# A change to a kernel

A Trainium2 kernel in raw Bass. Each change is traced through the code before it is run; then its result is given, and at the end why.

## The inputs

From the reference program:

~~~python
kernel_name = 'mk_prb_d1_jaxref_r8_e1c778'
~~~

The reference program's inputs, by name, type and shape:

~~~text
L0_attn_x: float32 [1, 1024, 256]
L0_attn_Wq: float32 [256, 256]
L0_attn_Wk: float32 [256, 256]
L0_attn_Wv: float32 [256, 256]
L0_attn_Wg: float32 [256, 16]
L0_attn_bg: float32 [16]
L0_attn_Wo: float32 [256, 256]
L0_attn_bo: float32 [256]
L0_ffn_W_q: float32 [256, 128]
L0_ffn_keys: float32 [2, 64, 64]
L0_ffn_down_embed: float32 [512, 256]
L0_ffn_up_embed: float32 [512, 256]
L0_ffn_gate_w: float32 [256, 1024]
L0_ffn_up_w: float32 [256, 1024]
L0_ffn_down_w: float32 [1024, 256]
~~~

## The kernel

This version passes the check below. Parts that the changes do not touch are left out, as marked.

~~~python
from contextlib import ExitStack
import concourse.bass as bass
from concourse import mybir
F32 = mybir.dt.float32
F32R = mybir.dt.float32r
BF16 = mybir.dt.bfloat16
U32 = mybir.dt.uint32
ALU = mybir.AluOpType
ACT = mybir.ActivationFunctionType
AX = mybir.AxisListType
P = 128
N_TOK = 1024
HID = 256
KC = HID // P
NT = N_TOK // P
NG = NT
HEADS = 16
D = HID // HEADS
HG = 2
HPG = HEADS // HG
PAIRS = HEADS // 2
PW = 3 * D
TILE = 32
INTER = 1024
MC = INTER // P
NEXP = 512
EC = NEXP // P
NKEY = 64
TOPK = 8
NXI = NEXP // NKEY
EPS_DEN = 1e-6
EPS_LN = 1e-5
BETA_MIN, BETA_MAX = 0.8, 0.9995
MARK = -3.0e38
HALVES = 2
HT = N_TOK // HALVES
GPH = NG // HALVES
CPH = NT // HALVES
RANKED = 2
SPREAD = 32.0
HI, LO = 0, 1
PASSES = ((HI, HI), (HI, LO), (LO, HI))
FRONT = 4
START, PERIOD = 3, 7
def main_order():
    order = []
    for half in range(HALVES):
# ... lines 48 to 57 left out
def place_order(order):
    places = []
    for kind, i in order:
        if kind == "fin0":
            places += [("pT", i), ("fin", i)] if i % GPH == 0 else [("fin", i)]
        elif kind == "fin1":
            places += [("pT", i + 1)] if i % GPH < GPH - 1 else []
        elif kind != "fin2":
            places.append((kind, i))
    return places
ORDER = main_order()
PLACES = place_order(ORDER)
PLACE_OF = {what: n for n, what in enumerate(PLACES)}
CONST_PARTS = [("ident", P), ("xno", NXI * TOPK), ("chunkcol", NT), ("parity", 2), ("key32", NKEY), ("rank1", TOPK), ("causal", P),
               ("headblock", P), ("cos", NT * D), ("sin", NT * D), ("headrows", HG * P)]
def const_columns():
    at, out = 0, {}
    for name, n in CONST_PARTS:
        out[name] = (at, at + n)
        at += n
    return out, at
def build(nc, x, w_qk, w_vr, w_gu, w_de, w_down, w_ue, w_o, bg, bo, consts, out):
# ... lines 80 to 83 left out
    with ExitStack() as ctx:
        def sb(name, shape, dt=F32):
            return ctx.enter_context(nc.sbuf_tensor(name, shape, dt))
        def sem(name):
            return ctx.enter_context(nc.semaphore(name))
        bank = [ctx.enter_context(nc.psum_tensor(f"bank{i}", [P, 512], F32)) for i in range(8)]
# ... lines 90 to 96 left out
        yT = sb("yT", [P, HG, HT])
# ... lines 98 to 100 left out
        ROPES = 2
        ropeA = sb("ropeA", [P, ROPES, 2 * HID])
        def q_masked(c):
            return ring[:, c % 2, 0:2 * HG * P].rearrange("p (u o n) -> p u o n", u=HG, o=2)
        def q_plain(c):
            return ring[:, c % 2, 2 * HG * P:3 * HG * P].rearrange("p (u n) -> p u n", u=HG)
        def k_plain(c):
            return ring[:, c % 2, 3 * HG * P:4 * HG * P].rearrange("p (u n) -> p u n", u=HG)
        coef = sb("coef", [P, 2, EC, P])
# ... lines 110 to 113 left out
        state = sb("state", [P, HG, P])
# ... lines 115 to 119 left out
        WQK, WVG, WQR, KEYS = range(4)
        EARLY = ((KC, 2 * HID), (KC, HID + HEADS), (KC, P), (2, 2 * NKEY))
        N_EARLY = sum(k * n for k, n in EARLY)
        early = sb("early", [P, N_EARLY])
        early_p = sb("early_p", [P, 2, N_EARLY - 4 * NKEY], F32R)
        sc = early[:, 0:2048].rearrange("p (s b n) -> p s b n", s=2, b=2)
        def early_at(i):
            return sum(k * n for k, n in EARLY[:i])
        def early_w(i, part=None):
            k, n = EARLY[i]
            t = early if part is None else early_p[:, part]
            return t[:, early_at(i):early_at(i + 1)].rearrange("p (k n) -> p k n", k=k)
# ... lines 132 to 134 left out
        def stage(w):
            return (prob2[:, w] if w < 2 else mid2[:, w - 2]).rearrange("p (k n) -> p k n", k=KC)
        sil = sb("sil", [P, 2, HT])
        phi = sb("phi", [P, NT, 2 * HID])
# ... lines 139 to 167 left out
        upd = sb("upd", [P, HG, P])
        zt = sb("zt", [P, 2, HID])
# ... lines 170 to 173 left out
        enddec = sb("enddec", [P, HG, NT])
        den = sb("den", [P, HEADS])
        qscale = sb("qscale", [P, 2, HEADS])
        def con(name):
            a, b = cols[name]
            return cst[:, a:b] if b <= n_kept else recur[:, a - n_kept:b - n_kept]
        ident = con("ident")
        names = """x0_in x1_in x2_in x3_in ident_in rope_in kept_in headrows_in qk_in vr_in gu0_in gu1_in gu2_in gu3_in de_in down_in
            bg_in bo_in ue_in wo_in x_again0 x_again1 x_again2 x_again3 v_zero ones_ready stat_ready aggr_ready std_in
            std_ready rstd_ready xn_ready xnT_done xnT_hi xnT_lo qk_w_hi qk_w_lo vr_w_hi vr_w_lo gu_hi gu0_lo gu1_lo gu2_lo gu3_lo
            qr_done qrT_ready route_done route_ready z_ready zb_ready zexp_ready zden_ready zrec_ready beta_ready
            betaT_done decT_ready dec_done dec_ready rdec_ready endcol_ready enddec_done enddec_ready qk_done v_done v_ready
            ropeAB_ready rot_ready feat_in phi_ready kp_ready deT_hi deT_lo top_ready topi_ready xi_ready yi_ready pair_ready
            pair8_ready marked_ready chosen_ready pexp_ready tdif_ready etop_ready wdif_ready xw_exp yw_exp psel_ready rowcount_ready
            rowsum_ready total_ready rtotal_ready ymatch_ready yrank_ready xmatch_ready xmatchc_ready xcount_ready beyond_ready
            beyond1_ready xw_ready prob0_ready prob1_ready prob2_ready prob_ready zc_done zt_ready qz_ready densum_ready den_ready
            qscale_ready qs_ready tr_done k_ready qp_ready qm_ready s_done sc_ready u_done upd_ready state_ready y_done yT_ready
            gate_done up_done silu_ready mlp_ready h_done h_ready pT_done coef_ready fin_done xb_ready fin_ready
            out_done""".split()
        S = {n: sem(n) for n in names}
        block = ctx.enter_context(nc.Block())
        def group_cols(g, within=N_TOK):
            T, j = divmod(g % (2 * within // (2 * P)), 2)
            return slice(T * 2 * P + j, (T + 1) * 2 * P - 1 + j, 2)
        def steps(n):
            return [(c, n - START - PERIOD * c) for c in range(NT) if 0 <= n - START - PERIOD * c <= 8]
        def place(kind, i):
            return bank[PLACE_OF[kind, i] % 3]
        def wait_place_free(eng, kind, i):
            n = PLACE_OF[kind, i]
# ... lines 204 to 218 left out
            elif was == "pT":
                eng.wait_ge(S["coef_ready"], j + 1)
            else:
                eng.wait_ge(S["fin_ready"], j + 1)
        def gate_up(w, part):
            at = (w // 2) * 2 * HID
            return (gate_p, up_p)[w % 2][:, part, :, at:at + 2 * HID]
        def split_weights(eng, ops, w):
            eng.wait_ge(S["gu_hi"], w + 1)
            ops.tensor_tensor(gate_up(w, LO), stage(w), gate_up(w, HI).bitcast(F32), ALU.subtract).then_inc(S[f"gu{w}_lo"], 1)
        @block.sync
        def _(sp):
            def x_in(T):
                sp.dma_start(x_sb[:, 2 * T:2 * T + 2, :].rearrange("p j d -> p (j d)"), x_g[:, T, :]).then_inc(S[f"x{T}_in"], 16)
            def gate_up_in(w):
                sp.dma_start(stage(w), w_gu[:, w, :].rearrange("p (k n) -> p k n", k=KC)).then_inc(S[f"gu{w}_in"], 16)
# ... lines 235 to 252 left out
            for T in range(NG // 2):
                sp.wait_ge(S["u_done"], T + 1)
                sp.dma_start(phi[:, T, :], x_g[:, T, :]).then_inc(S[f"x_again{T}"], 16)
            for T in range(NG // 2):
                sp.wait_ge(S["fin_ready"], 2 * T + 2)
                sp.dma_start(out_g[:, T, :], phi[:, T, :]).then_inc(S["out_done"], 16)
            sp.wait_ge(S["out_done"], 16 * (NG // 2))
        @block.gpsimd
        def _(pool):
# ... lines 262 to 268 left out
            def weights_lo():
                pool.wait_ge(S["vr_w_hi"], 1)
                at = slice(early_at(WVG), early_at(KEYS))
                g.tensor_tensor(early_p[:, LO, at], early[:, at], early_p[:, HI, at].bitcast(F32), ALU.subtract).then_inc(S["vr_w_lo"], 1)
            def rotate(t):
                pool.wait_ge(S["ropeAB_ready"], 2 * t + 2)
                a, b = (z.rearrange("p (h s d) -> p h s d", s=2, d=D // 2) for z in (ropeA[:, t % ROPES], phi[:, t]))
                for s in range(2):
                    g.tensor_tensor(a[:, :, s, :], a[:, :, s, :], b[:, :, 1 - s, :], ALU.add).then_inc(S["rot_ready"], 1)
            def key_scale(t):
                pool.wait_ge(S["phi_ready"], t + 1)
                pool.wait_ge(S["rdec_ready"], 1)
                kk = phi[:, t, HID:2 * HID].rearrange("p (h d) -> p h d", d=D)
                g.tensor_tensor(kk, kk, rdec[:, t].unsqueeze(2).broadcast_to([P, HEADS, D]), ALU.mult).then_inc(S["kp_ready"], 1)
            def query_dot(c):
                pool.wait_ge(S["zt_ready"], c + 1)
                if c >= 1:
                    pool.wait_ge(S["densum_ready"], c)
                g.tensor_tensor(qz[:], phi[:, c, 0:HID], zt[:, c % 2], ALU.mult).then_inc(S["qz_ready"], 1)
            def query_scale(c):
                pool.wait_ge(S["qscale_ready"], c + 1)
                pool.wait_ge(S["qz_ready"], c + 1)
                qq = phi[:, c, 0:HID].rearrange("p (h d) -> p h d", d=D)
                g.tensor_tensor(qq, qq, qscale[:, c % 2].unsqueeze(2).broadcast_to([P, HEADS, D]), ALU.mult).then_inc(S["qs_ready"], 1)
            def pair_sums():
                for side in range(2):
                    pool.wait_ge(S["top_ready"], NG * side + NG)
                g.tensor_tensor(pair.rearrange("p g (a b) -> p g a b", b=TOPK),
                                top[:, 0].unsqueeze(3).broadcast_to([P, NG, TOPK, TOPK]),
                                top[:, 1].unsqueeze(2).broadcast_to([P, NG, TOPK, TOPK]), ALU.add).then_inc(S["pair_ready"], 1)
            def weight_exponents():
                for side in range(2):
                    pool.wait_ge(S["top_ready"], NG * side + NG)
                g.tensor_tensor(etop[:], top, top[:, :, :, 0:1].broadcast_to([P, 2, NG, TOPK]), ALU.subtract).then_inc(S["tdif_ready"], 1)
                g.tensor_tensor(xw[:], route[:, 0, :, 0:NXI], top[:, 0, :, 0:1].broadcast_to([P, NG, NXI]), ALU.subtract).then_inc(S["wdif_ready"], 1)
                g.tensor_tensor(yw[:], route[:, 1], top[:, 1, :, 0:1].broadcast_to([P, NG, NKEY]), ALU.subtract).then_inc(S["wdif_ready"], 1)
            def weigh_pairs():
                pool.wait_ge(S["etop_ready"], 1)
                pool.wait_ge(S["marked_ready"], NG)
                g.tensor_tensor(pair.rearrange("p g (a b) -> p g a b", b=TOPK),
                                etop[:, 0].unsqueeze(3).broadcast_to([P, NG, TOPK, TOPK]),
                                etop[:, 1].unsqueeze(2).broadcast_to([P, NG, TOPK, TOPK]), ALU.mult).then_inc(S["pexp_ready"], 1)
                pool.wait_ge(S["chosen_ready"], 1)
                pool.wait_ge(S["pexp_ready"], 1)
                g.tensor_tensor(pair, pair, chosen, ALU.mult).then_inc(S["psel_ready"], 1)
            def count_x():
                pool.wait_ge(S["xmatch_ready"], 1)
                pool.wait_ge(S["rowcount_ready"], 1)
                g.tensor_tensor(xmatch, xmatch, rowcount[:].unsqueeze(2).broadcast_to([P, NG, NXI, TOPK]), ALU.mult).then_inc(S["xmatchc_ready"], 1)
            def scale_xw():
                pool.wait_ge(S["xw_exp"], 1)
                pool.wait_ge(S["rtotal_ready"], 1)
                g.tensor_tensor(xw[:], xw[:], rtotal[:].unsqueeze(2).broadcast_to([P, NG, NXI]), ALU.mult).then_inc(S["xw_ready"], 1)
            def probabilities(q):
                b = q % GPH
                pool.wait_ge(S["prob0_ready"], q + 1)
                pool.wait_ge(S["yw_exp"], 1)
                g.tensor_tensor(prob[:, b], prob[:, b], yw[:, q].unsqueeze(1).broadcast_to([P, NXI, NKEY]), ALU.mult).then_inc(S["prob1_ready"], 1)
                pool.wait_ge(S["prob1_ready"], q + 1)
                pool.wait_ge(S["xw_ready"], 1)
                g.tensor_tensor(prob[:, b], prob[:, b], xw[:, q].unsqueeze(2).broadcast_to([P, NXI, NKEY]), ALU.mult).then_inc(S["prob2_ready"], 1)
                pool.wait_ge(S["prob2_ready"], q + 1)
                pool.wait_ge(S["beyond1_ready"], 2)
                g.tensor_tensor(prob[:, b, NXI - 1, NKEY - 1:NKEY], prob[:, b, NXI - 1, NKEY - 1:NKEY], beyond1[:, q:q + 1], ALU.add).then_inc(S["prob_ready"], 1)
            def add_bias(T):
                pool.wait_ge(S[f"x_again{T}"], 16)
                pool.wait_ge(S["bo_in"], 16)
                g.tensor_tensor(fin[:, 2 * T:2 * T + 2], fin[:, 2 * T:2 * T + 2], bo_sb[:].unsqueeze(1).broadcast_to([P, 2, HID]), ALU.add).then_inc(S["xb_ready"], 1)
# ... lines 337 to 347 left out
            for n, (kind, i) in enumerate(ORDER):
                for c, step in steps(n):
                    if step == 1:
                        query_dot(c)
                    if step == 2:
                        query_scale(c)
                    if step == 3 and 2 <= c + 1 < NT:
                        key_scale(c + 1)
                if kind == "qk":
# ... lines 357 to 370 left out
        def _(act):
            a = nc.scalar
            def root(T):
                act.wait_ge(S["std_in"], T + 1)
                a.activation(std[:, 2 * T:2 * T + 2], std[:, 2 * T:2 * T + 2], ACT.Sqrt).then_inc(S["std_ready"], 1)
            def early_hi(first, last, when, event):
                act.wait_ge(S[when], 16)
                at = slice(early_at(first), early_at(last))
                a.activation(early_p[:, HI, at], early[:, at], ACT.Copy).then_inc(S[event], 1)
            def xnT_hi(g):
                act.wait_ge(S["xnT_done"], g + 1)
                a.activation(xnT[:, HI, :, group_cols(g)], bank[g % 3][:, 0:2 * P].rearrange("p (k n) -> p k n", k=KC), ACT.Copy).then_inc(S["xnT_hi"], 1)
            def copy_queries(half):
                act.wait_ge(S["qr_done"], half + 1)
                a.activation(qrT[:, half * 512:half * 512 + 512], bank[half][:], ACT.Copy).then_inc(S["qrT_ready"], 1)
            def copy_route(half):
                act.wait_ge(S["route_done"], half + 1)
                a.activation(route[:, half].rearrange("p g n -> p (g n)"), bank[3 + half][:], ACT.Copy).then_inc(S["route_ready"], 1)
            def copy_v(t):
                act.wait_ge(S["v_done"], t + 1)
                b = bank[6 + t % 2]
                a.activation(vpad[:, t].rearrange("p r (s d) -> p r s d", d=D)[:, :, 0:3:2, :],
                             b[:, 0:HID].rearrange("p (r s d) -> p r s d", s=2, d=D), ACT.Copy).then_inc(S["v_ready"], 1)
                a.activation(beta[:, t * HEADS:(t + 1) * HEADS], b[:, HID:HID + HEADS], ACT.Copy).then_inc(S["z_ready"], 1)
            def weights_hi(w):
                act.wait_ge(S[f"gu{w}_in"], 16)
                a.activation(gate_up(w, HI), stage(w), ACT.Copy).then_inc(S["gu_hi"], 1)
            def deT_hi():
                act.wait_ge(S["de_in"], 16)
                a.activation(deT[:, HI], de_sb, ACT.Copy).then_inc(S["deT_hi"], 1)
            def features(t):
                act.wait_ge(S["rot_ready"], 2 * t + 2)
                a.activation(phi[:, t], ropeA[:, t % ROPES], ACT.Relu).then_inc(S["feat_in"], 1)
                a.activation(ropeA[:, t % ROPES], ropeA[:, t % ROPES], ACT.Exp).then_inc(S["feat_in"], 1)
            def silu(u):
                act.wait_ge(S["gate_done"], u + 1)
                if u >= 2:
                    act.wait_ge(S["mlp_ready"], u - 1)
                a.activation(sil[:, u % 2], place("gate", u)[:], ACT.Silu).then_inc(S["silu_ready"], 1)
            def copy_heads(c):
                act.wait_ge(S["tr_done"], c + 1)
                if c >= 2:
                    act.wait_ge(S["y_done"], c - 1)
                kq = bank[5][:].rearrange("p (w u n) -> p w u n", w=2, u=HG)
                a.activation(k_plain(c), kq[:, 1], ACT.Copy).then_inc(S["k_ready"], 1)
                for o in range(2):
                    a.activation(q_masked(c)[:, :, o, :], kq[:, 0], ACT.Copy, scale=con("parity")[:, o:o + 1]).then_inc(S["qm_ready"], 1)
                a.activation(q_plain(c), kq[:, 0], ACT.Copy).then_inc(S["qp_ready"], 1)
            def copy_y(c):
                act.wait_ge(S["y_done"], c + 1)
                if c >= CPH:
                    act.wait_ge(S["fin_done"], 2 * ((c - CPH) // 2) + 2)
                at = (c % CPH) * P
                a.activation(yT[:, :, at:at + P], bank[7][:, 0:HID].rearrange("p (u n) -> p u n", u=HG), ACT.Copy).then_inc(S["yT_ready"], 1)
            def expert_silu(v):
                act.wait_ge(S["h_done"], v + 1)
                if v == 0:
                    act.wait_ge(S["rowsum_ready"], 1)
                    act.wait_ge(S["xcount_ready"], 1)
                if v == EC:
                    act.wait_ge(S["coef_ready"], GPH)
                a.activation(hT[:, v % EC, :], place("h", v)[:], ACT.Silu).then_inc(S["h_ready"], 1)
            root(0)
            root(1)
            xnT_hi(0)
            xnT_hi(1)
            early_hi(WQK, WVG, "qk_in", "qk_w_hi")
            xnT_hi(2)
            xnT_hi(3)
            early_hi(WVG, KEYS, "vr_in", "vr_w_hi")
            root(2)
            root(3)
            xnT_hi(4)
            xnT_hi(5)
            weights_hi(0)
            xnT_hi(6)
            xnT_hi(7)
            weights_hi(1)
            features(0)
            act.wait_ge(S["v_zero"], 1)
            for t in range(4):
                copy_v(t)
            features(1)
            for t in range(4, NT):
                copy_v(t)
            weights_hi(2)
# ... lines 457 to 465 left out
            act.wait_ge(S["dec_done"], 1)
            a.activation(dec[:].rearrange("p t h -> p (t h)"), bank[5][:, 0:P], ACT.Copy).then_inc(S["dec_ready"], 1)
            act.wait_ge(S["tdif_ready"], 1)
            a.activation(etop[:], etop[:], ACT.Exp).then_inc(S["etop_ready"], 1)
# ... lines 470 to 472 left out
            for n, (kind, i) in enumerate(ORDER):
                if kind == "gate":
                    silu(i)
                if kind == "h":
                    expert_silu(i)
                for c, step in steps(n):
                    if step == 3:
                        copy_heads(c)
                    if step == 7:
                        copy_y(c)
                if n == 8:
# ... lines 484 to 487 left out
        def _(pe):
            t_ = nc.tensor
            def product(out_, pairs_):
                n = len(pairs_) * len(PASSES)
                i = 0
                for lhs, rhs in pairs_:
                    for a, b in PASSES:
                        mm = t_.matmul(out_, lhs(a), rhs(b), start=i == 0, stop=i == n - 1)
                        i += 1
                return mm
            def transpose_xn(g):
                pe.wait_ge(S["xn_ready"], g + 1)
                if g >= 3:
                    pe.wait_ge(S["xnT_lo"], g - 2)
                for k in range(KC):
                    mm = t_.transpose(bank[g % 3][:, k * P:(k + 1) * P], xn[:, g % 2, k * P:(k + 1) * P], ident)
                mm.then_inc(S["xnT_done"], 1)
            def queries(half):
                pe.wait_ge(S["vr_w_lo"], 1)
                pe.wait_ge(S["xnT_lo"], NG)
                product(bank[half][:], [(lambda s, k=k: early_w(WQR, s)[:, k, :], lambda s, k=k: xnT[:, s, k, half * 512:half * 512 + 512])
                                        for k in range(KC)]).then_inc(S["qr_done"], 1)
            def routing(half):
                pe.wait_ge(S["qrT_ready"], half + 1)
                pe.wait_ge(S["ropeAB_ready"], 2 * FRONT)
                for i in range(4):
                    c = (4 * half + i) * P
                    mm = t_.matmul(bank[3 + half][:, i * P:(i + 1) * P], qrT[:, c:c + P], early_w(KEYS)[:, half, :], start=True, stop=True)
                mm.then_inc(S["route_done"], 1)
            def v_and_z(t):
                if t == 0:
                    pe.wait_ge(S["vr_w_lo"], 1)
                if t % 2 == 0:
                    pe.wait_ge(S["xnT_lo"], t + 2)
                if t >= 2:
                    pe.wait_ge(S["z_ready"], t - 1)
                product(bank[6 + t % 2][:, 0:HID + HEADS], [(lambda s, k=k: xnT[:, s, k, t * P:(t + 1) * P], lambda s, k=k: early_w(WVG, s)[:, k, :])
                                                            for k in range(KC)]).then_inc(S["v_done"], 1)
            def queries_keys(t):
                if t < FRONT:
                    o = bank[3 + t % 3]
                    if t == 0:
                        pe.wait_ge(S["qk_w_lo"], 1)
                    if t % 2 == 0:
                        pe.wait_ge(S["xnT_lo"], t + 2)
                    if t >= 3:
                        pe.wait_ge(S["ropeAB_ready"], 2 * (t - 2))
                else:
                    o = place("qk", t)
                    wait_place_free(pe, "qk", t)
                product(o[:], [(lambda s, k=k: xnT[:, s, k, t * P:(t + 1) * P], lambda s, k=k: early_w(WQK, s)[:, k, :])
                               for k in range(KC)]).then_inc(S["qk_done"], 1)
            def beta_transpose():
                pe.wait_ge(S["ropeAB_ready"], 2 * FRONT)
                pe.wait_ge(S["beta_ready"], 1)
                t_.transpose(bank[5][:, 0:P], beta, ident).then_inc(S["betaT_done"], 1)
            def decay_transpose():
                pe.wait_ge(S["decT_ready"], 1)
                t_.transpose(bank[5][:, 0:P], decT, ident).then_inc(S["dec_done"], 1)
                pe.wait_ge(S["endcol_ready"], 1)
                pe.wait_ge(S["headrows_in"], 16)
                pe.wait_ge(S["z_ready"], NT)
                for hg in range(HG):
                    mm = t_.matmul(bank[7][:, hg * NT:(hg + 1) * NT], headrows[:, hg * P:(hg + 1) * P], endcol[:], start=True, stop=True)
                mm.then_inc(S["enddec_done"], 1)
            def gate_or_up(kind, u):
                w_p, first, event = (gate_p, 0, "gate_done") if kind == "gate" else (up_p, 1, "up_done")
                m, half = u % MC, u // MC
                if half == 0 and m % 4 == 0:
                    pe.wait_ge(S[f"gu{first + 2 * (m // 4)}_lo"], 1)
                wait_place_free(pe, kind, u)
                product(place(kind, u)[:], [(lambda s, k=k: w_p[:, s, k, m * P:(m + 1) * P], lambda s, k=k: xnT[:, s, k, half * HT:(half + 1) * HT])
                                            for k in range(KC)]).then_inc(S[event], 1)
            def down_embed_products(v):
                e, half = v % EC, v // EC
                if v == 0:
                    pe.wait_ge(S["deT_lo"], 1)
                wait_place_free(pe, "h", v)
                product(place("h", v)[:], [(lambda s, k=k: deT[:, s, k, e * P:(e + 1) * P], lambda s, k=k: xnT[:, s, k, half * HT:(half + 1) * HT])
                                           for k in range(KC)]).then_inc(S["h_done"], 1)
            def denominators(c):
                pe.wait_ge(S["kp_ready"], c + 1)
                if c == 0:
                    pe.wait_ge(S["kept_in"], 16)
                    pe.wait_ge(S["z_ready"], NT)
                else:
                    pe.wait_ge(S["upd_ready"], 2 * c)
                zb = bank[6][:, 0:HID]
                mm = t_.matmul(zb, con("causal"), phi[:, c, HID:2 * HID], start=True, stop=c == 0)
                if c >= 1:
                    pe.wait_ge(S["zt_ready"], c)
                    mm = t_.matmul(zb, ident[:, P - 1:P].broadcast_to([P, P]), zt[:, (c - 1) % 2], start=False, stop=True)
                mm.then_inc(S["zc_done"], 1)
            def head_transposes(c):
                pe.wait_ge(S["qs_ready"], c + 1)
                if c == 0:
                    pe.wait_ge(S["dec_ready"], 1)
                else:
                    pe.wait_ge(S["qp_ready"], c)
                for i in range(2 * HG):
                    mm = t_.transpose(bank[5][:, i * P:(i + 1) * P], phi[:, c, i * P:(i + 1) * P], ident)
                mm.then_inc(S["tr_done"], 1)
            def scores(c, half):
                pe.wait_ge(S["k_ready"], c + 1)
                pe.wait_ge(S["qm_ready"], 2 * c + 2)
                n = 2 * c + half
                if n >= 1:
                    pe.wait_ge(S["sc_ready"], 2 * n)
                else:
                    pe.wait_ge(S["route_ready"], 2)
                for u in range(HG):
                    for b in range(2):
                        at = slice(TILE * (2 * half + b), TILE * (2 * half + b) + TILE)
                        mm = t_.matmul(bank[3 + b][:, u * 2 * P:(u + 1) * 2 * P], k_plain(c)[at, u, :],
                                       q_masked(c)[at, u, :, :].rearrange("p o n -> p (o n)"), start=True, stop=True)
                        if u == HG - 1:
                            mm.then_inc(S["s_done"], 1)
            def chunk_update(c):
                if c == 0:
                    pe.wait_ge(S["v_ready"], NT)
                pe.wait_ge(S["zt_ready"], c + 1)
                for hg in range(HG):
                    mm = t_.matmul(bank[6][:, hg * P:(hg + 1) * P], phi[:, c, HID + hg * P:HID + (hg + 1) * P],
                                   vpad[:, c, 4 * hg:4 * hg + 4, :].rearrange("p r (s d) -> p r s d", d=D)[:, :, 0:3:2, :], start=True, stop=True)
                mm.then_inc(S["u_done"], 1)
            def outputs(c):
                pe.wait_ge(S["sc_ready"], 4 * c + 4)
                if c == 0:
                    pe.wait_ge(S["enddec_ready"], 1)
                else:
                    pe.wait_ge(S["yT_ready"], c)
                    pe.wait_ge(S["state_ready"], 2 * c)
                    pe.wait_ge(S["qp_ready"], c + 1)
                    for u in range(HG):
                        t_.matmul(bank[7][:, u * P:(u + 1) * P], state[:, u, :], q_plain(c)[:, u, :], start=u == 0, stop=False, skip_group_check=True)
                for u in range(HG):
                    for o in range(2):
                        for tile in range(4):
                            at = (2 * u + o) * P
                            mm = t_.matmul(bank[7][TILE * tile:TILE * tile + TILE, u * P:(u + 1) * P],
                                           vpad[:, c, 4 * u + tile, o * D:o * D + TILE], sc[:, tile // 2, tile % 2, at:at + P],
                                           start=c == 0 and u == 0 and o == 0, stop=u == HG - 1 and o == 1, skip_group_check=True)
                mm.then_inc(S["y_done"], 1)
            def prob_transposes(g):
                wait_place_free(pe, "pT", g)
                pe.wait_ge(S["prob_ready"], g + 1)
                for e in range(EC):
                    mm = t_.transpose(place("pT", g)[:, e * P:(e + 1) * P], prob[:, g % GPH, 2 * e:2 * e + 2, :].rearrange("p i j -> p (i j)"), ident)
                mm.then_inc(S["pT_done"], 1)
            def down_products(g, part):
                o = place("fin", g)[:, 0:HID]
                if part == 0:
                    if g % GPH == 0:
                        prob_transposes(g)
                    wait_place_free(pe, "fin", g)
                    pe.wait_ge(S["mlp_ready"], (g // GPH + 1) * MC)
                    if g == 0:
                        pe.wait_ge(S["down_in"], 16)
                for m in range(4 * part, 4 * part + 4):
                    t_.matmul(o, mid[:, m, group_cols(g, HT)], down[:, m, :], start=m == 0, stop=False)
                if part == 1 and g % GPH < GPH - 1:
                    prob_transposes(g + 1)
            def last_products(g):
                o = place("fin", g)[:, 0:HID]
                if g == 0:
                    pe.wait_ge(S["wo_in"], 16)
                    pe.wait_ge(S["ue_in"], 16)
                pe.wait_ge(S["yT_ready"], 2 * (g // 2) + 2)
                for k in range(HG):
                    t_.matmul(o, yT[:, k, group_cols(g, HT)], wo[:, k, :], start=False, stop=False)
                pe.wait_ge(S["coef_ready"], g + 1)
                for e in range(EC):
                    mm = t_.matmul(o, coef[:, g % 2, e, :], ue[:, e, :], start=False, stop=e == EC - 1)
                mm.then_inc(S["fin_done"], 1)
            pe.wait_ge(S["ident_in"], 16)
            for g in range(4):
# ... lines 664 to 673 left out
            queries_keys(3)
            for t in range(2, NT):
                v_and_z(t)
            queries(0)
            queries(1)
            routing(0)
            routing(1)
            beta_transpose()
            for n, (kind, i) in enumerate(ORDER):
                if kind in ("gate", "up"):
                    gate_or_up(kind, i)
                elif kind == "h":
                    down_embed_products(i)
                elif kind == "qk":
                    queries_keys(i)
                elif kind == "fin2":
                    last_products(i)
                else:
                    down_products(i, 0 if kind == "fin0" else 1)
                if n == 0:
                    decay_transpose()
                for c, step in steps(n):
                    if step == 0:
                        denominators(c)
                    if step == 3:
                        head_transposes(c)
                    if step == 5:
                        scores(c, 0)
                        if c < NT - 1:
                            chunk_update(c)
                    if step == 6:
                        scores(c, 1)
                    if step == 7:
                        outputs(c)
        @block.vector
        def _(dve):
            v = nc.vector
            def statistics(T):
                dve.wait_ge(S[f"x{T}_in"], 16)
                for g in (2 * T, 2 * T + 1):
                    v.bn_stats(stats[:, g, :], x_sb[:, g, :]).then_inc(S["stat_ready"], 1)
                for g in (2 * T, 2 * T + 1):
                    dve.wait_ge(S["stat_ready"], g + 1)
                    v.bn_aggr(mv[:, g, :], stats[:, g, :]).then_inc(S["aggr_ready"], 1)
                dve.wait_ge(S["aggr_ready"], 2 * T + 2)
                v.tensor_scalar(std[:, 2 * T:2 * T + 2], mv[:, 2 * T:2 * T + 2, 1], EPS_LN, None, ALU.add).then_inc(S["std_in"], 1)
            def xnT_lo(g):
                dve.wait_ge(S["xnT_hi"], g + 1)
                gc = group_cols(g)
                v.tensor_tensor(xnT[:, LO, :, gc], bank[g % 3][:, 0:2 * P].rearrange("p (k n) -> p k n", k=KC), xnT[:, HI, :, gc].bitcast(F32),
                                ALU.subtract).then_inc(S["xnT_lo"], 1)
            def rope(t):
                dve.wait_ge(S["qk_done"], t + 1)
                if t == 0:
                    dve.wait_ge(S["rope_in"], 16)
                o = bank[3 + t % 3] if t < FRONT else place("qk", t)
                if t >= ROPES:
                    dve.wait_ge(S["phi_ready"], t - ROPES + 1)
                b = o[:].rearrange("p (h d) -> p h d", d=D)
                for z, w in ((ropeA[:, t % ROPES], "cos"), (phi[:, t], "sin")):
                    v.tensor_tensor(z.rearrange("p (h d) -> p h d", d=D), b,
                                    con(w)[:, t * D:(t + 1) * D].unsqueeze(1).broadcast_to([P, 2 * HEADS, D]), ALU.mult).then_inc(S["ropeAB_ready"], 1)
            def feature(t):
                dve.wait_ge(S["feat_in"], 2 * t + 2)
                v.scalar_tensor_tensor(phi[:, t, :], ropeA[:, t % ROPES], 1.0, phi[:, t], ALU.min, ALU.add).then_inc(S["phi_ready"], 1)
            def gate_bias():
                dve.wait_ge(S["z_ready"], NT)
                dve.wait_ge(S["bg_in"], 16)
                b3 = beta.rearrange("p (t h) -> p t h", h=HEADS)
                v.tensor_tensor(b3, b3, bg_sb[:].unsqueeze(1).broadcast_to([P, NT, HEADS]), ALU.add).then_inc(S["zb_ready"], 1)
            def gate_decay():
                dve.wait_ge(S["zexp_ready"], 1)
                v.tensor_scalar(beta, beta, 1.0, None, ALU.add).then_inc(S["zden_ready"], 1)
                dve.wait_ge(S["zden_ready"], 1)
                v.reciprocal(beta, beta).then_inc(S["zrec_ready"], 1)
                dve.wait_ge(S["zrec_ready"], 1)
                v.tensor_scalar(beta, beta, BETA_MIN, BETA_MAX, ALU.max, ALU.min).then_inc(S["beta_ready"], 1)
            def scan_decay():
                dve.wait_ge(S["betaT_done"], 1)
                dve.wait_ge(S["ones_ready"], 1)
                v.tensor_tensor_scan(decT, bank[5][:, 0:P], ones, 1.0, ALU.mult, ALU.min).then_inc(S["decT_ready"], 1)
                dve.wait_ge(S["decT_ready"], 1)
                v.tensor_scalar(endcol[:], con("chunkcol"), decT[:, P - 1:P], None, ALU.mult).then_inc(S["endcol_ready"], 1)
            def keep_decay():
                dve.wait_ge(S["dec_ready"], 1)
                v.reciprocal(rdec[:].rearrange("p t h -> p (t h)"), dec[:].rearrange("p t h -> p (t h)")).then_inc(S["rdec_ready"], 1)
                dve.wait_ge(S["enddec_done"], 1)
                v.tensor_copy(enddec[:].rearrange("p k t -> p (k t)"), bank[7][:, 0:HG * NT]).then_inc(S["enddec_ready"], 1)
            def early_lo():
                dve.wait_ge(S["qk_w_hi"], 1)
                at = slice(early_at(WQK), early_at(WVG))
                v.tensor_tensor(early_p[:, LO, at], early[:, at], early_p[:, HI, at].bitcast(F32), ALU.subtract).then_inc(S["qk_w_lo"], 1)
            def embed_lo():
                dve.wait_ge(S["deT_hi"], 1)
                v.tensor_tensor(deT[:, LO], de_sb, deT[:, HI].bitcast(F32), ALU.subtract).then_inc(S["deT_lo"], 1)
            def best(side):
                dve.wait_ge(S["route_ready"], side + 1)
                for g in range(NG):
                    v.max(top[:, side, g, :], route[:, side, g, :]).then_inc(S["top_ready"], 1)
            def best_at(side):
                for g in range(NG):
                    dve.wait_ge(S["top_ready"], NG * side + g + 1)
                    v.max_index(topi[:, side, g, :], top[:, side, g, :], route[:, side, g, :]).then_inc(S["topi_ready"], 1)
            def best_pairs():
                dve.wait_ge(S["pair_ready"], 1)
                for g in range(NG):
                    v.max(pair8[:, g, :], pair[:, g, :]).then_inc(S["pair8_ready"], 1)
            def mark_pairs():
                for g in range(NG):
                    dve.wait_ge(S["pair8_ready"], g + 1)
                    v.match_replace(chosen[:, g, :], pair8[:, g, :], pair[:, g, :], MARK).then_inc(S["marked_ready"], 1)
            def indices():
                dve.wait_ge(S["topi_ready"], 2 * NG)
                v.tensor_copy(xi[:], topi[:, 0]).then_inc(S["xi_ready"], 1)
                v.tensor_scalar(yi[:], topi[:, 1], SPREAD, None, ALU.mult).then_inc(S["yi_ready"], 1)
                dve.wait_ge(S["yi_ready"], 1)
                v.tensor_tensor(yi[:], yi[:], con("rank1").unsqueeze(1).broadcast_to([P, NG, TOPK]), ALU.add).then_inc(S["yi_ready"], 1)
            def count_pairs():
                dve.wait_ge(S["marked_ready"], NG)
                v.tensor_scalar(chosen, chosen, MARK, None, ALU.is_equal).then_inc(S["chosen_ready"], 1)
                dve.wait_ge(S["chosen_ready"], 1)
                v.tensor_reduce(rowcount[:], chosen.rearrange("p g (a b) -> p g a b", b=TOPK), AX.X, ALU.add).then_inc(S["rowcount_ready"], 1)
            def match_x():
                dve.wait_ge(S["xi_ready"], 1)
                v.tensor_tensor(xmatch, xi[:].unsqueeze(2).broadcast_to([P, NG, NXI, TOPK]),
                                con("xno").rearrange("p (i a) -> p i a", a=TOPK).unsqueeze(1).broadcast_to([P, NG, NXI, TOPK]), ALU.is_equal).then_inc(S["xmatch_ready"], 1)
# ... lines 800 to 814 left out
            def rank_y(n):
                gs = slice(n * RANKED, (n + 1) * RANKED)
                dve.wait_ge(S["yi_ready"], 2)
                if n >= 1:
                    dve.wait_ge(S["yrank_ready"], n)
                v.tensor_tensor(ymatch[:], con("key32").unsqueeze(1).unsqueeze(3).broadcast_to([P, RANKED, NKEY, TOPK]),
                                yi[:, gs, :].unsqueeze(2).broadcast_to([P, RANKED, NKEY, TOPK]), ALU.subtract).then_inc(S["ymatch_ready"], 1)
                dve.wait_ge(S["ymatch_ready"], n + 1)
                v.tensor_reduce(yrank[:, gs, :], ymatch[:], AX.X, ALU.min, apply_absolute_value=True).then_inc(S["yrank_ready"], 1)
            def prob_mask(g):
                dve.wait_ge(S["xcount_ready"], 1)
                dve.wait_ge(S["yrank_ready"], g // RANKED + 1)
                if g < GPH:
                    for w in range(2):
                        dve.wait_ge(S[f"gu{w}_lo"], 1)
                else:
                    dve.wait_ge(S["pT_done"], g - GPH + 1)
                v.tensor_tensor(prob[:, g % GPH], yrank[:, g].unsqueeze(1).broadcast_to([P, NXI, NKEY]),
                                xcount[:, g].unsqueeze(2).broadcast_to([P, NXI, NKEY]), ALU.is_le).then_inc(S["prob0_ready"], 1)
            def mlp(u):
                dve.wait_ge(S["silu_ready"], u + 1)
                dve.wait_ge(S["up_done"], u + 1)
                if u >= MC:
                    dve.wait_ge(S["fin_done"], GPH)
                elif u >= 4:
                    dve.wait_ge(S[f"gu{2 + (u - 4) // 2}_lo"], 1)
                v.tensor_tensor(mid[:, u % MC, :], sil[:, u % 2], place("up", u)[:], ALU.mult).then_inc(S["mlp_ready"], 1)
            def key_sums(c):
                dve.wait_ge(S["zc_done"], c + 1)
                dve.wait_ge(S["dec_ready"], 1)
                if c >= 2:
                    dve.wait_ge(S["qz_ready"], c - 1)
                v.tensor_tensor(zt[:, c % 2].rearrange("p (h d) -> p h d", d=D), bank[6][:, 0:HID].rearrange("p (h d) -> p h d", d=D),
                                dec[:, c].unsqueeze(2).broadcast_to([P, HEADS, D]), ALU.mult).then_inc(S["zt_ready"], 1)
            def query_weights(c):
                dve.wait_ge(S["qz_ready"], c + 1)
                v.tensor_reduce(den[:], qz[:].rearrange("p (h d) -> p h d", d=D), AX.X, ALU.add).then_inc(S["densum_ready"], 1)
                dve.wait_ge(S["densum_ready"], c + 1)
                v.scalar_tensor_tensor(den[:], den[:], EPS_DEN, rdec[:, c], ALU.add, ALU.mult).then_inc(S["den_ready"], 1)
                dve.wait_ge(S["den_ready"], c + 1)
                if c >= 2:
                    dve.wait_ge(S["qs_ready"], c - 1)
                v.reciprocal(qscale[:, c % 2], den[:]).then_inc(S["qscale_ready"], 1)
            def mask(c, half):
                if half == 0 and c >= 1:
                    dve.wait_ge(S["y_done"], c)
                for b in range(2):
                    dve.wait_ge(S["s_done"], 4 * c + 2 * half + b + 1)
                    v.tensor_tensor(sc[:, half, b, :].rearrange("p (i n) -> p i n", n=P), bank[3 + b][:].rearrange("p (i n) -> p i n", n=P),
                                    con("causal").unsqueeze(1).broadcast_to([P, 4, P]), ALU.mult).then_inc(S["sc_ready"], 1)
            def chunk_sum(c):
                dve.wait_ge(S["u_done"], c + 1)
                if c >= 1:
                    dve.wait_ge(S["state_ready"], 2 * c)
                for hg in range(HG):
                    v.scalar_tensor_tensor(upd[:, hg], bank[6][:, hg * P:(hg + 1) * P], enddec[:, hg, c:c + 1],
                                           con("headblock"), ALU.mult, ALU.mult).then_inc(S["upd_ready"], 1)
            def advance_state(c):
                if c >= 1:
                    dve.wait_ge(S["y_done"], c + 1)
                for hg in range(HG):
                    dve.wait_ge(S["upd_ready"], 2 * c + hg + 1)
                    if c == 0:
                        v.tensor_copy(state[:, hg], upd[:, hg]).then_inc(S["state_ready"], 1)
                    else:
                        v.scalar_tensor_tensor(state[:, hg], state[:, hg], enddec[:, hg, c:c + 1], upd[:, hg], ALU.mult, ALU.add).then_inc(S["state_ready"], 1)
            def coef_product(g):
                dve.wait_ge(S["pT_done"], g + 1)
                dve.wait_ge(S["h_ready"], (g // GPH + 1) * EC)
                if g >= 2:
                    dve.wait_ge(S["fin_done"], g - 1)
                v.tensor_tensor(coef[:, g % 2], place("pT", g)[:].rearrange("p (e n) -> p e n", n=P),
                                hT[:, :, group_cols(g, HT)], ALU.mult).then_inc(S["coef_ready"], 1)
            def finish(g):
                dve.wait_ge(S["fin_done"], g + 1)
                dve.wait_ge(S["xb_ready"], g // 2 + 1)
                v.tensor_tensor(fin[:, g], place("fin", g)[:, 0:HID], fin[:, g], ALU.add).then_inc(S["fin_ready"], 1)
            def normalise(T):
                dve.wait_ge(S["std_ready"], T + 1)
                v.reciprocal(rstd[:, 2 * T:2 * T + 2], std[:, 2 * T:2 * T + 2]).then_inc(S["rstd_ready"], 1)
                dve.wait_ge(S["rstd_ready"], T + 1)
                for g in (2 * T, 2 * T + 1):
                    if g >= 2:
                        dve.wait_ge(S["xnT_done"], g - 1)
                    v.tensor_scalar(xn[:, g % 2, :], x_sb[:, g, :], mv[:, g, 0:1], rstd[:, g:g + 1], ALU.subtract, ALU.mult).then_inc(S["xn_ready"], 1)
# ... lines 900 to 932 left out
            for n, (kind, i) in enumerate(ORDER):
# ... lines 934 to 954 left out
                if n in (37, 39, 41, 43):
                    prob_mask(GPH + (n - 37) // 2)
                for c, step in steps(n):
                    if step == 8 and c < NT - 1:
                        advance_state(c)
                    if step == 2:
                        query_weights(c)
                if kind == "up":
# ... lines 963 to 971 left out
                if kind == "fin2":
                    finish(i)
                for c, step in steps(n):
                    if step == 6:
                        mask(c, 1)
                    if step == 0:
                        key_sums(c)
                    if step == 5:
                        mask(c, 0)
                        if c < NT - 1:
                            chunk_sum(c)
def constants():
# ... lines 984 to 986 left out
    def put(name, a):
        lo, hi = cols[name]
        c[:, lo:hi] = np.broadcast_to(np.asarray(a, np.float32).reshape(-1 if np.ndim(a) == 1 else P, *([] if np.ndim(a) == 1 else [-1])), (P, hi - lo))
    p = np.arange(P)
    put("ident", np.eye(P))
# ... lines 992 to 994 left out
    half = D // 2
    inv_freq = np.float32(1.0) / np.float32(10000.0) ** (np.arange(half, dtype=np.float32) / np.float32(half))
    token = (np.arange(NT)[None, :] * P + p[:, None]).astype(np.float32) % np.float32(N_TOK)
    freqs = token[:, :, None] * inv_freq.astype(np.float32)
    put("cos", np.concatenate([np.cos(freqs)] * 2, axis=2).reshape(P, -1))
# ... lines 1000 to 1002 left out
    put("xno", np.repeat(np.arange(NXI), TOPK))
    put("chunkcol", p[:, None] // HEADS == np.arange(NT)[None])
    put("headrows", (p[:, None] % HEADS == (np.arange(HEADS).repeat(D))[None]))
    return c
def kernel(**inputs):
# ... lines 1008 to 1010 left out
    def rows(w):
        w = np.asarray(w)
        return w.reshape(-1, P, w.shape[1]).transpose(1, 0, 2)
    def lay(*parts):
        return np.ascontiguousarray(np.concatenate([a.reshape(P, -1) for a in parts], axis=1))
    w = {n.split("_", 2)[2]: np.asarray(inputs[n]) for n in inputs}
    keys = np.zeros((P, 2, 2 * NKEY), np.float32)
    for half in range(2):
# ... lines 1019 to 1032 left out
    }
    nc = bacc.Bacc("TRN2", target_bir_lowering=False, num_devices=1)
    args = []
    for name, a in arrays.items():
        arrays[name] = a = np.ascontiguousarray(a)
        args.append(nc.dram_tensor(name, a.shape, mybir.dt.from_np(a.dtype), kind="ExternalInput").ap())
    arrays["constants"] = constants()
    args.append(nc.dram_tensor("constants", arrays["constants"].shape, F32, kind="ExternalInput").ap())
    out = nc.dram_tensor("out", (1, N_TOK, HID), F32, kind="ExternalOutput").ap()
# ... lines 1042 to 1045 left out
~~~

## The check

Each version is built for the chip and then run in the instruction-level simulator with its race detector on. The run must end, and the outputs must be finite and agree with the reference within bounds. A version can fail by a data race, a semaphore race, a deadlock, NaN or inf, wrong values, a read of memory that it has not written, or a refusal by the build. The simulator fills memory that was never written with NaN and refuses most reads of bytes that still belong to an earlier tile.

## Change 1, to the kernel above

~~~diff
--- before.py
+++ after.py
@@ -569,10 +569,10 @@
                 pe.wait_ge(S["kp_ready"], c + 1)
                 if c == 0:
                     pe.wait_ge(S["kept_in"], 16)
-                    pe.wait_ge(S["z_ready"], NT)
+                    pe.wait_ge(S["enddec_ready"], 1)
                 else:
                     pe.wait_ge(S["upd_ready"], 2 * c)
-                zb = bank[6][:, 0:HID]
+                zb = bank[7][:, 0:HID]
                 mm = t_.matmul(zb, con("causal"), phi[:, c, HID:2 * HID], start=True, stop=c == 0)
                 if c >= 1:
                     pe.wait_ge(S["zt_ready"], c)
@@ -583,22 +583,23 @@
                 if c == 0:
                     pe.wait_ge(S["dec_ready"], 1)
                 else:
-                    pe.wait_ge(S["qp_ready"], c)
+                    pe.wait_ge(S["sc_ready"], 4 * c)
                 for i in range(2 * HG):
                     mm = t_.transpose(bank[5][:, i * P:(i + 1) * P], phi[:, c, i * P:(i + 1) * P], ident)
                 mm.then_inc(S["tr_done"], 1)
-            def scores(c, half):
+            def scores(c):
                 pe.wait_ge(S["k_ready"], c + 1)
                 pe.wait_ge(S["qm_ready"], 2 * c + 2)
-                n = 2 * c + half
-                if n >= 1:
-                    pe.wait_ge(S["sc_ready"], 2 * n)
+                pe.wait_ge(S["qp_ready"], c + 1)
+                if c >= 1:
+                    pe.wait_ge(S["sc_ready"], 4 * c)
                 else:
                     pe.wait_ge(S["route_ready"], 2)
+                    pe.wait_ge(S["z_ready"], NT)
                 for u in range(HG):
-                    for b in range(2):
-                        at = slice(TILE * (2 * half + b), TILE * (2 * half + b) + TILE)
-                        mm = t_.matmul(bank[3 + b][:, u * 2 * P:(u + 1) * 2 * P], k_plain(c)[at, u, :],
+                    for tile in range(4):
+                        at = slice(TILE * tile, TILE * tile + TILE)
+                        mm = t_.matmul(bank[3 + tile][:, u * 2 * P:(u + 1) * 2 * P], k_plain(c)[at, u, :],
                                        q_masked(c)[at, u, :, :].rearrange("p o n -> p (o n)"), start=True, stop=True)
                         if u == HG - 1:
                             mm.then_inc(S["s_done"], 1)
@@ -606,15 +607,17 @@
                 if c == 0:
                     pe.wait_ge(S["v_ready"], NT)
                 pe.wait_ge(S["zt_ready"], c + 1)
+                if c >= 1:
+                    pe.wait_ge(S["yT_ready"], c)
                 for hg in range(HG):
-                    mm = t_.matmul(bank[6][:, hg * P:(hg + 1) * P], phi[:, c, HID + hg * P:HID + (hg + 1) * P],
+                    mm = t_.matmul(bank[7][:, hg * P:(hg + 1) * P], phi[:, c, HID + hg * P:HID + (hg + 1) * P],
                                    vpad[:, c, 4 * hg:4 * hg + 4, :].rearrange("p r (s d) -> p r s d", d=D)[:, :, 0:3:2, :], start=True, stop=True)
                 mm.then_inc(S["u_done"], 1)
             def outputs(c):
                 pe.wait_ge(S["sc_ready"], 4 * c + 4)
-                if c == 0:
-                    pe.wait_ge(S["enddec_ready"], 1)
-                else:
+                if c < NT - 1:
+                    pe.wait_ge(S["zt_ready"], c + 2)
+                if c >= 1:
                     pe.wait_ge(S["yT_ready"], c)
                     pe.wait_ge(S["state_ready"], 2 * c)
                     pe.wait_ge(S["qp_ready"], c + 1)
@@ -698,11 +701,9 @@
                     if step == 3:
                         head_transposes(c)
                     if step == 5:
-                        scores(c, 0)
+                        scores(c)
                         if c < NT - 1:
                             chunk_update(c)
-                    if step == 6:
-                        scores(c, 1)
                     if step == 7:
                         outputs(c)
         @block.vector
@@ -844,7 +845,7 @@
                 dve.wait_ge(S["dec_ready"], 1)
                 if c >= 2:
                     dve.wait_ge(S["qz_ready"], c - 1)
-                v.tensor_tensor(zt[:, c % 2].rearrange("p (h d) -> p h d", d=D), bank[6][:, 0:HID].rearrange("p (h d) -> p h d", d=D),
+                v.tensor_tensor(zt[:, c % 2].rearrange("p (h d) -> p h d", d=D), bank[7][:, 0:HID].rearrange("p (h d) -> p h d", d=D),
                                 dec[:, c].unsqueeze(2).broadcast_to([P, HEADS, D]), ALU.mult).then_inc(S["zt_ready"], 1)
             def query_weights(c):
                 dve.wait_ge(S["qz_ready"], c + 1)
@@ -859,15 +860,16 @@
                 if half == 0 and c >= 1:
                     dve.wait_ge(S["y_done"], c)
                 for b in range(2):
-                    dve.wait_ge(S["s_done"], 4 * c + 2 * half + b + 1)
-                    v.tensor_tensor(sc[:, half, b, :].rearrange("p (i n) -> p i n", n=P), bank[3 + b][:].rearrange("p (i n) -> p i n", n=P),
+                    tile = 2 * half + b
+                    dve.wait_ge(S["s_done"], 4 * c + tile + 1)
+                    v.tensor_tensor(sc[:, half, b, :].rearrange("p (i n) -> p i n", n=P), bank[3 + tile][:].rearrange("p (i n) -> p i n", n=P),
                                     con("causal").unsqueeze(1).broadcast_to([P, 4, P]), ALU.mult).then_inc(S["sc_ready"], 1)
             def chunk_sum(c):
                 dve.wait_ge(S["u_done"], c + 1)
                 if c >= 1:
                     dve.wait_ge(S["state_ready"], 2 * c)
                 for hg in range(HG):
-                    v.scalar_tensor_tensor(upd[:, hg], bank[6][:, hg * P:(hg + 1) * P], enddec[:, hg, c:c + 1],
+                    v.scalar_tensor_tensor(upd[:, hg], bank[7][:, hg * P:(hg + 1) * P], enddec[:, hg, c:c + 1],
                                            con("headblock"), ALU.mult, ALU.mult).then_inc(S["upd_ready"], 1)
             def advance_state(c):
                 if c >= 1:
~~~

### Trace

1. The hunks in diff order.
   - `denominators`: the c = 0 wait becomes `enddec_ready` 1 instead of `z_ready` NT. The accumulator `zb` moves from `bank[6]` to `bank[7]`.
   - `head_transposes`: for c ≥ 1 the wait becomes `sc_ready` 4c instead of `qp_ready` c.
   - `scores`: one call now covers four tiles and writes banks 3 to 6. It adds a wait on `qp_ready` c+1, and on `z_ready` NT at c = 0.
   - `chunk_update`: output moves to `bank[7]`, with a wait on `yT_ready` c for c ≥ 1.
   - `outputs`: the `enddec_ready` wait goes. `zt_ready` c+2 is added for c < NT-1.
   - PE loop: `scores(c)` is called once at step 5, and the step 6 call goes.
   - Vector: `key_sums` and `chunk_sum` read `bank[7]`, and `mask` reads `bank[3 + tile]`.

2. Does the first use of bank 7 follow its earlier users? At c = 0, `denominators` waits `enddec_ready` 1, which `keep_decay` raises on its copy out of bank 7. That copy follows `enddec_done`, and `decay_transpose` itself waited `z_ready` NT before writing bank 7, so the `copy_v` reads are behind it. Closed by that chain.

3. Can the earlier `enddec_ready` wait block at n = 3? The call of `keep_decay` is on left-out lines. However, `denominators(0)` already waits `kp_ready`, `key_scale` waits `rdec_ready`, and `rdec_ready` comes from the first half of `keep_decay`. The second half needs `enddec_done`, which PE produces in `decay_transpose` at n = 0, three places before `denominators(0)`. This wait is met.

4. Is bank 5 safe, now shared by the head transposes and score tile 2? `copy_heads(c)` reads bank 5 four times: one raising `k_ready`, two raising `qm_ready`, one raising `qp_ready`. `scores(c)` waits for `k_ready` c+1, `qm_ready` 2c+2 and `qp_ready` c+1, so all four reads are complete before tile 2 is written. In the other direction, `head_transposes(c)` waits `sc_ready` 4c, and the four masks of chunk c-1 bring that count to 4c. For c = 1 the value is 4, the total from `mask(0,0)` and `mask(0,1)`. Closed.

5. Do banks 3, 4 and 6 hold at the first `scores`? Banks 3 and 4 were read by `copy_route`, and `route_ready` 2 covers that. Bank 6 was last read by `copy_v`, and `z_ready` 8 covers it. For c ≥ 1, `sc_ready` 4c frees all four score banks. The Trainium skill's PSUM page says different row tiles must not access one bank at the same time; here each of the four row tiles has its own bank, and both u products of a bank use the same rows. The output is [128, 256] fp32 at column 0 or 256, at most one 2 KiB bank. The operands are legal.

6. Do the `s_done` counts match `mask`? With u = 1 the four tiles increment in order 0, 1, 2, 3, so chunk c takes the semaphore from 4c to 4c+4. `mask` waits 4c + tile + 1: values 1, 2, 3, 4 for c = 0 and 29 to 32 for c = 7. They agree, and sc index [half, b] matches `sc[:, tile // 2, tile % 2]`.

7. Can `scores(c)` itself wait on something PE issues later? At c = 0, n = 8, its inputs come from `copy_heads(0)` at n = 6, fed by `head_transposes(0)` at n = 6. All precede. `chunk_update(0)` then waits `zt_ready` 1, raised by `key_sums(0)` after `denominators(0)` at n = 3. Met.

8. The new line in `outputs` is `pe.wait_ge(S["zt_ready"], c + 2)`. Who raises it? Only `key_sums` prints an increment of `zt_ready`, one per chunk. The value c+2 therefore needs `key_sums(c+1)`, whose first line is `dve.wait_ge(S["zc_done"], c + 1)` with its own c, that is `zc_done` c+2 in terms of the `outputs` index. `zc_done` is incremented only at the end of `denominators`, so `denominators(c+1)` must have run on PE.

9. Is `denominators(c+1)` issued before `outputs(c)`? `steps(n)` returns pairs for `c in range(NT)`, ascending, with step n - 3 - 7c between 0 and 8.
   - n = 3: [(0, 0)], so `denominators(0)`.
   - n = 8: [(0, 5)], so `scores(0)` and `chunk_update(0)`.
   - n = 10: chunk 0 gives 7 and chunk 1 gives 0, so the list is [(0, 7), (1, 0)].

   The PE loop takes the pairs in list order. For (0, 7) only `if step == 7: outputs(c)` fires. `denominators(1)` belongs to the second pair, and it is placed after `outputs(0)` in the PE stream.

10. Values at that point: `outputs(0)` passes `sc_ready` 4, then waits `zt_ready` 2. The semaphore stands at 1, from `key_sums(0)`. Vector at n = 10 reaches `key_sums(1)` and waits `zc_done` 2, which stands at 1. The next `zc_done` increment lies behind the stopped PE wait. Could another engine release it? `phi` and `kp_ready` feed `denominators(1)`, but no other engine performs that product, so the cycle stays closed.

11. Does it recur or depend on timing? A middle trip, c = 3: n = 31 gives [(3, 7), (4, 0)], the same order. The last chunk, c = 7, skips the new wait, but it is never reached. The PE queue keeps its wait in program order; the Trainium skill's TensorE page allows only a pull-ahead of weight loads past matmuls and keeps matmuls in program order. No schedule meets the wait.

12. Is anything else met earlier? The original `outputs(0)` waited only for `enddec_ready`, which now stands at `denominators(0)`. `chunk_sum(0)` reads bank 7 after `u_done` 1, and the next bank 7 writer is already blocked. `key_sums(0)` reads bank 7 after `zc_done` 1, and `chunk_update(0)` overwrites it only after `zt_ready` 1. No unordered access shows before n = 10.

13. Weighing: the bank moves, counts and operands before n = 10 are each closed by a wait. The wait of `outputs(0)` on a product that the same engine issues next is certain on every schedule. The forecast is that PE stops at `outputs(0)`, Vector stops at `key_sums(1)`, and the run cannot end.

Verdict before the run: it deadlocks (chance of passing: 3 in 100).

### Result

The version deadlocked.

~~~text
DeadlockException: Deadlock detected!
simulate(): machine quiescent with 41 timeline(s) still parked — deadlock:
  Core 0: PE waits for DVE, DVE waits for PE.
  Core 0: PE is stuck at I-803 (Matmult, kernel.py:630): zt_ready (Sem204) is 1 and must be >= 2. DVE I-1848 (TensorTensor, kernel.py:8
~~~

## Trying a fix

Steps 8 to 10 found this fault: the message's `zt_ready` at 1, needed 2, is `outputs(0)` ahead of `denominators(1)` at n = 10. PE must issue `denominators(c+1)` first; dropping the wait instead would leave bank 7 unguarded against `copy_y`. The message is cut inside the DVE entry.

~~~diff
--- before.py
+++ after.py
@@ -699,4 +699,5 @@
                     if step == 0:
                         denominators(c)
+                for c, step in steps(n):
                     if step == 3:
                         head_transposes(c)
~~~

Bank 7 then runs `chunk_sum(c)`, `denominators(c+1)` after `upd_ready` 2c+2, `key_sums(c+1)`, `outputs(c)` after `zt_ready` c+2, `copy_y(c)`, and `chunk_update(c+1)` after `yT_ready` c+1. Each handover has its wait. The risk is a wait on left-out lines that makes `key_sums(c+1)` depend on `y_done` c+1, or `chunk_update(5)` reaching `yT_ready` 5 before `fin_done` 2 can be raised. Both look unlikely. Chance of passing: 88 in 100.

The patched version passed the check.

The pass confirms that the hoisted `denominators` call ends the cycle; it does not show a chip's behaviour, as the patched version was not run on one. The patch cures the fault and keeps every hunk of the change, giving up only the old PE order of `outputs(c)` before `denominators(c+1)`. "PE must issue `denominators(c+1)` first" holds while `outputs(c)` keeps its wait for `zt_ready` c+2. Replacing that wait by one on `yT_ready` in `denominators` was not tried. It would make `denominators(5)` at n = 38 need `yT_ready` 5 and so `fin_done` 2, and whether PE raises that count in time rests on the left-out lines of `main_order`. The forecast's risks were guesses at left-out lines. No other printed place needs mending.

## Why change 1 failed

The rule comes from the code: a wait cannot be met by work behind it on the same engine. Before the change the denominators used bank 6 and the outputs bank 7, so `outputs(c)` needed nothing from `key_sums(c+1)`. A chip would hang too: the Trainium skill, in its pages "TensorE: Matmul & The Clock Gate" and "Debugging Trainium Hangs", keeps matmuls in program order and lists unsatisfiable semaphore waits as a cause of hangs.

The trace in hindsight. The forecast before the run was right, and steps 8 to 10 decided it.

Step 12 is false in a detail: "The original `outputs(0)` waited only for `enddec_ready`". It first waited `sc_ready` 4c + 4, which is 4, and that line remains.

Step 3 rested partly on left-out lines, such as the call of `keep_decay`. The first result settles that the `enddec_ready` wait is met, since PE got past it to `outputs(0)`. Step 10 names `key_sums(1)` where the message's DVE line is cut off, so that end is likely rather than printed. The pass of the patched version, which moves only `denominators` in PE's order, bears out step 9.

To carry over. When a wait is added on one engine, trace its count to the instruction that must raise it, and check in the unrolled loop order that nothing on that path is issued later by the same engine.
